# A change to a kernel

A Trainium2 kernel in raw Bass. Each change is traced through the code before it is run; then its result is given, and at the end why.

## The inputs

From the reference program:

~~~python
kernel_name = 'mk_conv_preact_d4_conv_nchw16_r4_534e66'
~~~

The reference program's inputs, by name, type and shape:

~~~text
x: float32 [8, 16, 32, 32]
L0_conv_W: float32 [4, 4, 48, 48, 3, 3]
L0_conv_b: float32 [4, 4, 48]
L1_conv_K: float32 [3, 3, 16, 16]
L3_conv_W: float32 [4, 4, 48, 48, 3, 3]
L3_conv_b: float32 [4, 4, 48]
~~~

## The kernel

This version passes the check below.

~~~python
from contextlib import ExitStack
import numpy as np
import concourse.bass as bass
from concourse import mybir
F32 = mybir.dt.float32
F16 = mybir.dt.float16
ALU = mybir.AluOpType
ACT = mybir.ActivationFunctionType
AX = mybir.AxisListType
COLS, ROWS = 4, 4
N_GRID = COLS * ROWS
C = 16
RIGHT, UP, DOWN = range(3)
IMAGES, SIDE = 8, 32
HALVES = 2
NI = IMAGES // HALVES
PAIRS = SIDE // 2
PITCH = SIDE + 2
STORED = PAIRS + 1
PIX = PAIRS * SIDE
Q = 2 * C
TAPS = 6
W_SCALE = 256.0
GN_EPS = 1e-05
BANKS = 8
T_RING = 4
W_RING = 6
RAW_RING = 3
ACT_COPIES = {1: 2, 2: 1, 3: 1}
NOT_PACKED = ((1, 0), (1, 1), (3, 1), (3, 2), (3, 3))
COPIED_COLS = (0, COLS - 1)
ORDER = sorted(((c, r) for c in range(COLS) for r in range(ROWS)), key=lambda cr: (2 * cr[0] + cr[1], cr[0]))
def streams_in(c, r):
    if c == 0:
        return [DOWN]
    return [RIGHT] + [UP] * (r < ROWS - 1) + [DOWN] * (r > 0)
def streams_out(c, r):
    if c == COLS - 1:
        return [RIGHT] if r == ROWS - 1 else [DOWN]
    return [RIGHT] + [UP] * (r > 0) + [DOWN] * (r < ROWS - 1)
def copied(c, r):
    return [DOWN] if c in COPIED_COLS and DOWN in streams_out(c, r) else []
def target(c, r, stream):
    return {RIGHT: (c + 1, r), UP: (c + 1, r - 1), DOWN: (c, r + 1)}[stream]
ONE, TWO, TWO_PACKED, THREE, THREE_PACKED = range(5)
def scheme(c, r):
    plain = (c, r) in NOT_PACKED
    return {1: ONE, 2: TWO if plain else TWO_PACKED, 3: THREE if plain else THREE_PACKED}[len(streams_in(c, r))]
def places(c, r, stream):
    ins = streams_in(c, r)
    i = ins.index(stream)
    if len(ins) == 1:
        return [(0, 0, 0), (1, 1, 0), (0, 2, 0)]
    if len(ins) == 2:
        return [(0, i, 0), (1, 2 + i, 0)]
    return [(0, i, 0), (1, i, 1)]
def products(how):
    def taps(rows, plane, first):
        return [(rows, plane, tap % 2, tap // 2, first + tap) for tap in range(TAPS)]
    if how == ONE:
        return taps(3 * Q, 0, 0)
    if how == TWO:
        return taps(4 * Q, 0, 0) + taps(2 * Q, 0, TAPS)
    if how == TWO_PACKED:
        return taps(4 * Q, 0, 0) + [(4 * Q, 1, 0, dx, TAPS + dx) for dx in range(3)]
    if how == THREE:
        return taps(3 * Q, 0, 0) + taps(3 * Q, 1, 0) + taps(3 * Q, 0, TAPS)
    return taps(4 * Q, 0, 0) + [(3 * Q, 2, off, 0, 2 * TAPS + off) for off in range(2)] + taps(4 * Q, 1, TAPS)
WEIGHTS = {
    ONE: (3 * Q, TAPS, [(slice(2 * Q, 3 * Q), slice(0, TAPS), slice(0, TAPS))]),
    TWO: (4 * Q, TAPS, [(slice(0, 2 * Q), slice(0, TAPS), slice(TAPS, 2 * TAPS))]),
    TWO_PACKED: (4 * Q, TAPS, [(slice(2 * Q * off, 2 * Q * off + 2 * Q), slice(off, TAPS, 2), slice(TAPS, TAPS + 3))
                               for off in range(2)]),
    THREE: (3 * Q, TAPS, [(slice(0, 3 * Q), slice(0, TAPS), slice(TAPS, 2 * TAPS))]),
    THREE_PACKED: (4 * Q, 2 * TAPS + 2, [(slice(3 * Q, 4 * Q), slice(0, 2 * TAPS), slice(0, 2 * TAPS)),
                                         (slice(0, 3 * Q), slice(2 * TAPS, 2 * TAPS + 2), slice(2 * TAPS, 2 * TAPS + 2))]),
}
BLOCKS = 2 * TAPS + 2
TILES = {1: 4, 2: 2, 3: 1}
PACK_BANK = 0
PACK_FAR = 4
PACK_EARLY = 2
LAG = 0
CONV = (-1, -1)
SETS = [("L0", c, r) for c, r in ORDER] + [("L1",) + CONV] + [("L3", c, r) for c, r in ORDER]
def set_shape(s):
    if s[0] == "L1":
        return 1, 1
    return len(streams_in(*s[1:])), len(streams_out(*s[1:]))
def scheme_of(s):
    return ONE if s[0] == "L1" else scheme(*s[1:])
def banks_of(n_out):
    return NI // TILES[n_out]
def program_order():
    def half(b):
        first, second = ([("cell", i, b) for i in range(n, n + N_GRID)] for n in (0, N_GRID + 1))
        return ([("norm", 0, b)] + first + [("norm", 1, b), ("conv", N_GRID, b), ("norm", 2, b), ("gates", 2, b),
                                            ("norm", 3, b)] + second)
    lead, rest = half(0), half(1)
    steps = []
    for k in range(len(lead) + LAG):
        steps += lead[k:k + 1] + (rest[k - LAG:k - LAG + 1] if k >= LAG else [])
    return steps
def product_order(program):
    found, held = [], []
    for st in program:
        n = {"norm": 2, "gates": 1, "conv": 1}.get(st[0]) or banks_of(set_shape(SETS[st[1]])[1])
        todo = [(st, k) for k in range(n)]
        if st[0] != "cell":
            held += todo
            continue
        mine = [h for h in held if h[0][2] == st[2]]
        if mine:
            found += held
            held = []
        for job in todo:
            found.append(job)
            found += held[:1]
            held = held[1:]
        found += held
        held = []
    return found + held
def build(nc, x, weights, biases, consts, out):
    with ExitStack() as ctx:
        def sb(name, shape, dt):
            return ctx.enter_context(nc.sbuf_tensor(name, shape, dt))
        def sem(name):
            return ctx.enter_context(nc.semaphore(name))
        res = sb("res", [128, HALVES, PIX], F32)
        inp = [[sb(f"inp{b}{r}", [128, NI, 2, STORED, PITCH], F16) for r in range(ROWS)] for b in range(HALVES)]
        cell_out = [[sb(f"cell_out{b}{k}", [128, NI, 2, STORED, PITCH], F16) for k in range(2)] for b in range(HALVES)]
        normed16 = [sb(f"normed16_{b}", [128, 2, STORED, PITCH], F16) for b in range(HALVES)]
        normed = [sb(f"normed{b}", [128, PIX], F32) for b in range(HALVES)]
        act_out = sb("act_out", [128, T_RING, PIX], F32)
        raw = sb("raw", [128, RAW_RING, BLOCKS * 3 * Q], F32)
        w16 = sb("w16", [128, W_RING, BLOCKS * 3 * Q], F16)
        shifts = {(b, r): sb(f"shifts{b}{r}", [3 * Q, NI, STORED, SIDE], F16) for b in range(HALVES) for r in range(1, ROWS - 1)}
        bias = sb("bias", [128, 2 * COLS * ROWS], F32)
        const = sb("const", [128, 257], F32)
        averager, partner, row_mask = const[:, 0:128], const[:, 128:256], const[:, 256:257]
        stat6 = sb("stat6", [128, HALVES, 6], F32)
        stat = sb("stat", [128, HALVES, 16], F32)
        rowsum = sb("rowsum", [128, HALVES, SIDE], F32)
        prod = sb("prod", [128, HALVES, PIX], F32)
        gate = sb("gate", [128, HALVES, PAIRS], F32)
        bank = [ctx.enter_context(nc.psum_tensor(f"bank{i}", [128, PIX], F32)) for i in range(BANKS)]
        x_loaded = [sem(f"x_loaded{b}") for b in range(HALVES)]
        consts_loaded = sem("consts_loaded")
        raw_loaded = [sem(f"raw_loaded{i}") for i in range(RAW_RING)]
        raw_scaled = sem("raw_scaled")
        raw_high = sem("raw_high")
        low_step = sem("low_step")
        weights_ready = sem("weights_ready")
        zeroed = sem("zeroed")
        sums_ready = sem("sums_ready")
        act_bank_read = sem("act_bank_read")
        dve_bank_read = sem("dve_bank_read")
        high_done = sem("high_done")
        cell_written = sem("cell_written")
        dve_step = sem("dve_step")
        stat_ready = sem("stat_ready")
        var_ready = sem("var_ready")
        root_ready = sem("root_ready")
        rowsum_ready = sem("rowsum_ready")
        split_ready = sem("split_ready")
        dve_shifted = sem("dve_shifted")
        act_shifted = sem("act_shifted")
        dve_entered = sem("dve_entered")
        act_entered = sem("act_entered")
        stored = sem("stored")
        dve_shift_done = sem("dve_shift_done")
        act_shift_done = sem("act_shift_done")
        packed_early = sem("packed_early")
        packed = sem("packed")
        dve_moved = sem("dve_moved")
        act_moved = sem("act_moved")
        moved = {(b, r, s): sem(f"moved{b}_{r}_{s}") for b in range(HALVES) for r in range(ROWS) for s in range(3)}
        program = program_order()
        order = product_order(program)
        jobs = {st: [j for j, (o, _) in enumerate(order) if o == st] for st in program}
        emptied, counts = {}, {act_bank_read: 0, dve_bank_read: 0}
        for st in program:
            signal = act_bank_read if st[0] == "cell" else dve_bank_read
            for j in jobs[st]:
                counts[signal] += 1
                emptied[j] = (signal, counts[signal])
        number = {st: len([o for o in program[:program.index(st)] if o[0] == st[0]]) for st in program}
        feeding = [st for st in program if st[0] == "norm" and st[1] != 2]
        halves = {b: [st for st in program if st[0] == "cell" and st[2] == b] for b in range(HALVES)}
        def moves(st):
            _, i, b = st
            _, c, r = SETS[i]
            outs = streams_out(c, r)
            tiles = TILES[len(outs)]
            source = cell_out[b][cell_no[st] % 2]
            each = NI // tiles
            found = []
            for s in sorted(outs, reverse=True):
                g = outs.index(s)
                tc, tr = target(c, r, s)
                if tc == COLS or s in copied(c, r):
                    continue
                together = len(streams_in(tc, tr)) == 3
                for part, quad, plane in places(tc, tr, s)[:1 if together else None]:
                    parts, planes = (slice(0, 2),) * 2 if together else (slice(part, part + 1), slice(plane, plane + 1))
                    for t in range(tiles):
                        for par in range(2):
                            p = 128 // tiles * t + Q * g + C * par
                            d = Q * quad + C * par
                            found.append((moved[b, tr, s], source[p:p + C, 0:each, parts, 0:PAIRS],
                                          inp[b][tr][d:d + C, t * each:t * each + each, planes, par:par + PAIRS]))
            return found
        def copies(st, engine):
            _, i, b = st
            _, c, r = SETS[i]
            outs = streams_out(c, r)
            tiles = TILES[len(outs)]
            each = NI // tiles
            source = cell_out[b][cell_no[st] % 2]
            found = []
            for s in copied(c, r):
                tc, tr = target(c, r, s)
                for n, (part, quad, plane) in enumerate(places(tc, tr, s)):
                    if (ACT_COPIES[len(streams_in(tc, tr))] == n) != (engine == "act"):
                        continue
                    for t in range(tiles):
                        p = 128 // tiles * t + Q * outs.index(s)
                        to = inp[b][tr][:, t * each:t * each + each, plane]
                        found.append(((to[Q * quad:Q * quad + Q, :, 1:STORED], source[p:p + Q, 0:each, part, 0:PAIRS]),
                                      (to[Q * quad:Q * quad + C], source[p:p + C, 0:each, part])))
            return found
        copiers = {"dve": (dve_shift_done, dve_moved), "act": (act_shift_done, act_moved)}
        cells = [st for st in program if st[0] == "cell"]
        cell_no = {st: n for b in range(HALVES) for n, st in enumerate(halves[b])}
        packing = [st for st in cells if scheme(*SETS[st[1]][1:]) in (TWO_PACKED, THREE_PACKED)]
        packed_at = {}
        for st in packing:
            n, (_, c, r) = program.index(st), SETS[st[1]]
            def newest(streams):
                sources = [{RIGHT: (c - 1, r), UP: (c - 1, r + 1), DOWN: (c, r - 1)}[s] for s in streams]
                return max(m for m, o in enumerate(program[:n])
                           if o[0] == "cell" and o[2] == st[2] and SETS[o[1]][1:] in sources)
            ins = streams_in(c, r)
            if len(ins) == 3:
                at = program[max(n - PACK_EARLY, newest(ins[:2]) + 2)]
                packed_at.setdefault((at, 0), []).append(("early", st))
                ins = ins[2:]
            near = newest(ins) > n - PACK_FAR
            at = program[n - (1 if near else 2)]
            soon = DOWN in ins and DOWN in copied(c, r - 1)
            packed_at.setdefault((at, 0 if soon else min(PACK_BANK, len(jobs[at]) - 1) + 1), []).append(("late", st))
        places_of = sorted(packed_at, key=lambda a: (program.index(a[0]), a[1]))
        late = [st for place in places_of for which, st in packed_at[place] if which == "late"]
        early = [st for place in places_of for which, st in packed_at[place] if which == "early"]
        pack_no = {st: n + 1 for n, st in enumerate(late)}
        early_no = {st: n + 1 for n, st in enumerate(early)}
        copying = [st for st in cells if copied(*SETS[st[1]][1:])]
        copy_no = {st: n + 1 for n, st in enumerate(copying)}
        totals = {}
        arrivals, left = {}, {}
        for st in cells:
            _, i, b = st
            _, c, r = SETS[i]
            if (c, r) != (0, 0):
                for s in streams_in(c, r):
                    arrivals[st, s] = []
                    if r and s in copied(c, r - 1) and s == DOWN:
                        above = next(o for o in halves[b] if SETS[o[1]] == (SETS[i][0], c, r - 1))
                        arrivals[st, s] += [(done, copy_no[above]) for _, done in copiers.values()]
                    else:
                        arrivals[st, s].append((moved[b, r, s], totals[b, r, s]))
            for s in streams_out(c, r):
                tc, tr = target(c, r, s)
                n = len([m for m in moves(st) if m[0] is moved[b, tr, s]]) if tc < COLS else 0
                if n:
                    totals[b, tr, s] = totals.get((b, tr, s), 0) + 16 * n
                    left.setdefault(st, []).append((moved[b, tr, s], totals[b, tr, s]))
            if st in copy_no:
                left.setdefault(st, []).extend((done, copy_no[st]) for _, done in copiers.values())
        def written(st):
            return emptied[jobs[st][-1]][1]
        block = ctx.enter_context(nc.Block())
        @block.sync
        def _(sp):
            def load_weights(i):
                rows, blocks, _ = WEIGHTS[scheme_of(SETS[i])]
                width = blocks * set_shape(SETS[i])[1] * Q
                if i >= RAW_RING:
                    sp.wait_ge(weights_ready, i - RAW_RING + 1)
                sp.dma_start(raw[0:rows, i % RAW_RING, 0:width], weights[i, 0:rows, 0:width]).then_inc(
                    raw_loaded[i % RAW_RING], 16)
            for b in range(HALVES):
                sp.dma_start(res[:, b, :], x[b]).then_inc(x_loaded[b], 16)
            sp.dma_start(const[:, :], consts).then_inc(consts_loaded, 16)
            sp.dma_start(bias[:, :], biases).then_inc(consts_loaded, 16)
            for i in range(RAW_RING):
                load_weights(i)
            ahead = RAW_RING
            for st in cells:
                sp.wait_ge(cell_written, written(st))
                for signal, source, to in moves(st):
                    sp.dma_start(to, source).then_inc(signal, 16)
                while st[2] == 0 and ahead < len(SETS) and ahead <= st[1] + RAW_RING:
                    load_weights(ahead)
                    ahead += 1
            for b in range(HALVES):
                sp.dma_start(out[b], res[:, b, :]).then_inc(stored, 16)
            sp.wait_ge(stored, 16 * HALVES)
        @block.gpsimd
        def _(pool):
            for b in range(HALVES):
                last = pool.memset(normed16[b][:, :, :, :], 0.0)
            last.then_inc(zeroed, 1)
            for b in range(HALVES):
                for r in range(ROWS):
                    pool.memset(inp[b][r][:, :, 0, 0:STORED:PAIRS, :], 0.0)
                    last = pool.memset(inp[b][r][:, :, 1, 0:STORED:PAIRS, :], 0.0)
            last.then_inc(zeroed, 1)
            for b in range(HALVES):
                for k in range(2):
                    for part in range(2):
                        pool.memset(cell_out[b][k][:, :, part, :, 0:PITCH:PITCH - 1], 0.0)
                        last = pool.memset(cell_out[b][k][:, :, part, PAIRS, 1:1 + SIDE], 0.0)
            last.then_inc(zeroed, 1)
            n_lows = 0
            for i, s in enumerate(SETS):
                rows, blocks, lows = WEIGHTS[scheme_of(s)]
                m = set_shape(s)[1] * Q
                width = blocks * m
                slot = i % W_RING
                f = raw[0:rows, i % RAW_RING, 0:width]
                pool.wait_ge(raw_loaded[i % RAW_RING], 16 * (i // RAW_RING + 1))
                if i >= W_RING:
                    kind = "conv" if SETS[i - W_RING][0] == "L1" else "cell"
                    pool.wait_ge(sums_ready, jobs[kind, i - W_RING, HALVES - 1][-1] + 1)
                if i:
                    pool.wait_ge(weights_ready, i)
                pool.tensor_scalar(f, f, W_SCALE, None, ALU.mult).then_inc(raw_scaled, 1)
                pool.wait_ge(raw_scaled, i + 1)
                pool.tensor_copy(w16[0:rows, slot, 0:width], f).then_inc(raw_high, 1)
                pool.wait_ge(raw_high, i + 1)
                f, w = (v.rearrange("p (k m) -> p k m", m=m) for v in (raw[:, i % RAW_RING, 0:blocks * m],
                                                                       w16[:, slot, 0:BLOCKS * m]))
                for n, (lanes, loaded, to) in enumerate(lows):
                    if n:
                        n_lows += 1
                        low.then_inc(low_step, 1)
                        pool.wait_ge(low_step, n_lows)
                    low = pool.tensor_tensor(w[lanes, to], f[lanes, loaded], w[lanes, loaded], ALU.subtract)
                low.then_inc(weights_ready, 1)
        @block.tensor
        def _(pe):
            def conv(st, k):
                _, i, b = st
                n_in, n_out = set_shape(SETS[i])
                m, tiles = n_out * Q, TILES[n_out]
                r = 0 if st[0] == "conv" else SETS[i][2]
                steps = products(scheme_of(SETS[i]))
                j = jobs[st][k]
                for n, (rows, plane, off, dx, block_no) in enumerate(steps):
                    if k == 0 and st in pack_no and plane == 1 and steps[n - 1][1] != 1:
                        pe.wait_ge(packed, pack_no[st])
                    for t in range(tiles):
                        p, image = 128 // tiles * t, t * len(jobs[st]) + k
                        source = shifts[b, r][0:rows, image] if plane == 2 else inp[b][r][0:rows, image, plane]
                        last = pe.matmul(bank[j % BANKS][p:p + m, :],
                                         w16[0:rows, i % W_RING, block_no * m:block_no * m + m],
                                         source[:, off:off + PAIRS, dx:dx + SIDE],
                                         start=n == 0, stop=n == len(steps) - 1)
                last.then_inc(sums_ready, 1)
            pe.wait_ge(consts_loaded, 32)
            for j, (st, k) in enumerate(order):
                kind, i, b = st
                if j >= BANKS:
                    pe.wait_ge(*emptied[j - BANKS])
                if kind == "norm":
                    pe.wait_ge(stat_ready, 2 * number[st] + k + 1)
                    pe.matmul(bank[j % BANKS][:, 0:1], averager, stat[:, b, 4 * k:4 * k + 1],
                              start=True, stop=True).then_inc(sums_ready, 1)
                elif kind == "gates":
                    pe.wait_ge(rowsum_ready, number[st] + 1)
                    pe.matmul(bank[j % BANKS][:, 0:SIDE], partner, rowsum[:, b, :],
                              start=True, stop=True).then_inc(sums_ready, 1)
                else:
                    if k == 0:
                        pe.wait_ge(zeroed, 2)
                        pe.wait_ge(weights_ready, i + 1)
                        if kind == "conv" or SETS[i][1:] == (0, 0):
                            n = feeding.index(("norm", {0: 0, N_GRID: 1, N_GRID + 1: 3}[i], b)) + 1
                            pe.wait_ge(dve_entered, n)
                            pe.wait_ge(act_entered, n)
                        else:
                            for s in streams_in(*SETS[i][1:]):
                                for signal, count in arrivals[st, s]:
                                    pe.wait_ge(signal, count)
                            if st in early_no:
                                pe.wait_ge(packed_early, early_no[st])
                    conv(st, k)
        def enter(eng, copy, st, shares, shifted, entered):
            b, n = st[2], feeding.index(st)
            eng.wait_ge(split_ready, n + 1)
            for part, quad in shares:
                for j in range(NI):
                    last = copy(inp[b][0][Q * quad:Q * quad + Q, j, 0, 1:STORED, :],
                                normed16[b][Q * j:Q * j + Q, part, 0:PAIRS, :])
            last.then_inc(shifted, 1)
            eng.wait_ge(shifted, n + 1)
            for part, quad in shares:
                for j in range(NI):
                    last = copy(inp[b][0][Q * quad:Q * quad + C, j, 0, :, :],
                                normed16[b][Q * j:Q * j + C, part, :, :])
            last.then_inc(entered, 1)
        def copy_streams(eng, copy, name, st):
            if st not in copy_no:
                return
            shift_done, done = copiers[name]
            todo = copies(st, name)
            eng.wait_ge(cell_written, written(st))
            for (to, source), _ in todo:
                last = copy(to, source)
            last.then_inc(shift_done, 1)
            eng.wait_ge(shift_done, copy_no[st])
            for _, (to, source) in todo:
                last = copy(to, source)
            last.then_inc(done, 1)
        @block.scalar
        def _(act):
            act.wait_ge(consts_loaded, 32)
            act.wait_ge(zeroed, 2)
            n = 0
            for st in program:
                kind, i, b = st
                if kind == "norm":
                    act.wait_ge(var_ready, number[st] + 1)
                    act.activation(stat[:, b, 6:7], stat[:, b, 5:6], ACT.Sqrt).then_inc(root_ready, 1)
                    if st in feeding:
                        enter(act, act.copy, st, [(0, 2)], act_shifted, act_entered)
                elif kind == "cell":
                    _, c, r = SETS[i]
                    p = 3 * Q if set_shape(SETS[i])[1] == 3 else 128
                    col = (0 if i < N_GRID else N_GRID) + c * ROWS + r
                    for j in jobs[st]:
                        act.wait_ge(sums_ready, j + 1)
                        if n >= T_RING:
                            act.wait_ge(cell_written, n - T_RING + 1)
                        act.activation(act_out[0:p, n % T_RING, :], bank[j % BANKS][0:p, :], ACT.Relu,
                                       bias=bias[0:p, col:col + 1], scale=1.0 / W_SCALE).then_inc(act_bank_read, 1)
                        n += 1
                    copy_streams(act, act.copy, "act", st)
        @block.vector
        def _(dve):
            done = [0]
            def step(ins):
                done[0] += 1
                ins.then_inc(dve_step, 1)
                dve.wait_ge(dve_step, done[0])
            def norm(st):
                _, n, b = st
                s = [stat[:, b, k:k + 1] for k in range(16)]
                mean_job, var_job = jobs[st]
                if n == 0:
                    dve.wait_ge(x_loaded[b], 16)
                step(dve.bn_stats(stat6[:, b, :], res[:, b, :]))
                dve.bn_aggr(stat[:, b, 0:2], stat6[:, b, :]).then_inc(stat_ready, 1)
                dve.wait_ge(sums_ready, mean_job + 1)
                step(dve.tensor_copy(s[3], bank[mean_job % BANKS][:, 0:1]))
                dve.tensor_tensor(s[2], s[0], bank[mean_job % BANKS][:, 0:1], ALU.subtract).then_inc(dve_bank_read, 1)
                dve.wait_ge(dve_bank_read, emptied[mean_job][1])
                dve.scalar_tensor_tensor(s[4], s[2], s[2], s[1], ALU.mult, ALU.add).then_inc(stat_ready, 1)
                dve.wait_ge(sums_ready, var_job + 1)
                dve.tensor_copy(s[11], bank[var_job % BANKS][:, 0:1]).then_inc(dve_bank_read, 1)
                dve.wait_ge(dve_bank_read, emptied[var_job][1])
                dve.tensor_scalar(s[5], s[11], GN_EPS, None, ALU.add).then_inc(var_ready, 1)
                dve.wait_ge(var_ready, number[st] + 1)
                dve.wait_ge(root_ready, number[st] + 1)
                step(dve.reciprocal(s[7], s[6]))
                step(dve.scalar_tensor_tensor(s[8], s[5], s[7], s[6], ALU.mult, ALU.add))
                step(dve.tensor_scalar(s[9], s[8], 0.5, None, ALU.mult))
                step(dve.reciprocal(s[10], s[9]))
                step(dve.tensor_scalar(normed[b][:, :], res[:, b, :], s[3], s[10], ALU.subtract, ALU.mult))
            def split(st):
                b = st[2]
                t = normed[b][:, :].rearrange("p (a x) -> p a x", a=PAIRS)
                high = normed16[b][:, 0, 0:PAIRS, 1:1 + SIDE]
                dve.wait_ge(zeroed, 2)
                step(dve.tensor_copy(high, t))
                dve.tensor_tensor(normed16[b][:, 1, 0:PAIRS, 1:1 + SIDE], t, high, ALU.subtract).then_inc(split_ready, 1)
            def conv_add(st):
                b, j = st[2], jobs[st][0]
                y = bank[j % BANKS][:, :].rearrange("p (a x) -> p a x", a=PAIRS)
                r = res[:, b, :].rearrange("p (a x) -> p a x", a=PAIRS)
                dve.wait_ge(sums_ready, j + 1)
                step(dve.scalar_tensor_tensor(r[:, 0:PAIRS - 1, 0:SIDE - 1], y[:, 0:PAIRS - 1, 0:SIDE - 1],
                                              1.0 / W_SCALE, r[:, 0:PAIRS - 1, 0:SIDE - 1], ALU.mult, ALU.add))
                dve.scalar_tensor_tensor(r[:, PAIRS - 1, 0:SIDE - 1], y[:, PAIRS - 1, 0:SIDE - 1], row_mask,
                                         r[:, PAIRS - 1, 0:SIDE - 1], ALU.mult, ALU.add).then_inc(dve_bank_read, 1)
                dve.wait_ge(dve_bank_read, emptied[j][1])
            def gates(st):
                b, j = st[2], jobs[st][0]
                t = normed[b][:, :].rearrange("p (a x) -> p a x", a=PAIRS)
                pr = prod[:, b, :].rearrange("p (a x) -> p a x", a=PAIRS)
                dve.tensor_reduce(rowsum[:, b, :], t.rearrange("p a x -> p x a"), AX.X, ALU.add).then_inc(rowsum_ready, 1)
                dve.wait_ge(sums_ready, j + 1)
                total = bank[j % BANKS][:, 0:SIDE].unsqueeze(1).broadcast_to([128, PAIRS, SIDE])
                dve.tensor_tensor(pr, t, total, ALU.mult).then_inc(dve_bank_read, 1)
                dve.wait_ge(dve_bank_read, emptied[j][1])
                step(dve.tensor_reduce(gate[:, b, :], pr, AX.X, ALU.add))
                dots = gate[:, b, :].unsqueeze(2).broadcast_to([128, PAIRS, SIDE])
                step(dve.scalar_tensor_tensor(pr, dots, 0.0, t, ALU.is_gt, ALU.mult))
                step(dve.tensor_tensor(res[:, b, :], res[:, b, :], prod[:, b, :], ALU.add))
            def pack(at, bank_no):
                for which, st in packed_at.get((at, bank_no), []):
                    _, i, b = st
                    r = SETS[i][2]
                    to = inp[b][r]
                    ins = streams_in(*SETS[i][1:])
                    waits = ins[:2] if which == "early" else ins[-1:] if len(ins) == 3 else ins
                    for s in waits:
                        for signal, count in arrivals[st, s]:
                            dve.wait_ge(signal, count)
                    if which == "early":
                        for dx in range(3):
                            dve.tensor_copy(shifts[b, r][Q * dx:Q * dx + Q], to[0:Q, :, 0, :, dx:dx + SIDE])
                        dve.tensor_copy(to[3 * Q:4 * Q, :, 0], to[Q:2 * Q, :, 0]).then_inc(packed_early, 1)
                    elif len(ins) == 3:
                        dve.tensor_copy(to[3 * Q:4 * Q, :, 1], to[2 * Q:3 * Q, :, 0]).then_inc(packed, 1)
                    else:
                        for off in range(2):
                            last = dve.tensor_copy(to[2 * Q * off:2 * Q * off + 2 * Q, :, 1, 0:PAIRS],
                                                   to[0:2 * Q, :, 0, off:off + PAIRS])
                        last.then_inc(packed, 1)
            def cell(st):
                _, i, b = st
                last_cell = SETS[i][1:] == (COLS - 1, ROWS - 1)
                p = 3 * Q if set_shape(SETS[i])[1] == 3 else 128
                n = cell_no[st]
                if n >= 2:
                    for signal, count in left.get(halves[b][n - 2], []):
                        dve.wait_ge(signal, count)
                if n < 2:
                    dve.wait_ge(zeroed, 3)
                for k, j in enumerate(jobs[st]):
                    pack(st, k)
                    m = emptied[j][1] - 1
                    t = act_out[0:p, m % T_RING, :]
                    dve.wait_ge(act_bank_read, m + 1)
                    if last_cell:
                        dve.tensor_tensor(res[:, b, :], res[:, b, :], t, ALU.add).then_inc(cell_written, 1)
                        dve.wait_ge(cell_written, m + 1)
                    else:
                        t = t.rearrange("p (a x) -> p a x", a=PAIRS)
                        high = cell_out[b][n % 2][0:p, k, 0, 0:PAIRS, 1:1 + SIDE]
                        low = cell_out[b][n % 2][0:p, k, 1, 0:PAIRS, 1:1 + SIDE]
                        dve.tensor_copy(high, t).then_inc(high_done, 1)
                        highs[0] += 1
                        dve.wait_ge(high_done, highs[0])
                        dve.tensor_tensor(low, t, high, ALU.subtract).then_inc(cell_written, 1)
                pack(st, len(jobs[st]))
                copy_streams(dve, dve.tensor_copy, "dve", st)
            highs = [0]
            for st in program:
                if st[0] == "norm":
                    norm(st)
                    if st in feeding:
                        split(st)
                        enter(dve, dve.tensor_copy, st, [(0, 0), (1, 1)], dve_shifted, dve_entered)
                elif st[0] == "gates":
                    gates(st)
                elif st[0] == "conv":
                    conv_add(st)
                else:
                    cell(st)
    return nc
def to_lanes(x):
    v = x.reshape(HALVES, NI, C, PAIRS, 2, SIDE).transpose(0, 1, 4, 2, 3, 5)
    return np.ascontiguousarray(v.reshape(HALVES, 128, PIX))
def from_lanes(v):
    v = v.reshape(HALVES, NI, 2, C, PAIRS, SIDE).transpose(0, 1, 3, 4, 2, 5)
    return np.ascontiguousarray(v.reshape(IMAGES, C, SIDE, SIDE))
def weight_set(w, outs, how):
    n_in = w.shape[1] // C
    v = np.zeros((n_in, 2, C, 3, 2, len(outs), 2, C), w.dtype)
    for g, o in enumerate(outs):
        part = w[o * C:o * C + C].reshape(C, n_in, C, 3, 3)
        for off in range(2):
            for p_in in range(2):
                for p_out in range(2):
                    ky = 2 * off - p_in - p_out + 1
                    if 0 <= ky < 3:
                        v[:, p_in, :, :, off, g, p_out, :] = part[:, :, :, ky, :].transpose(1, 2, 3, 0)
    m = len(outs) * Q
    v = v.reshape(n_in * Q, TAPS * m)
    if how == THREE_PACKED:
        a = np.concatenate([v, v[Q:2 * Q]])
        b = np.concatenate([v, v[2 * Q:3 * Q]])
        shifts = v[0:Q].reshape(Q, 3, 2 * m).transpose(1, 0, 2).reshape(3 * Q, 2 * m)
        c = np.concatenate([shifts, np.zeros((Q, 2 * m), w.dtype)])
        return np.concatenate([a, b, c], axis=1)
    return np.concatenate([v] * {ONE: 3, TWO: 2, TWO_PACKED: 2, THREE: 1}[how])
def kernel(x, L0_conv_W, L0_conv_b, L1_conv_K, L3_conv_W, L3_conv_b):
    import concourse.bacc as bacc
    from concourse.bass_utils import run_bass_kernel_spmd
    x, k1 = np.asarray(x), np.asarray(L1_conv_K)
    grids = {"L0": (np.asarray(L0_conv_W), np.asarray(L0_conv_b)), "L3": (np.asarray(L3_conv_W), np.asarray(L3_conv_b))}
    weights = np.zeros((len(SETS), 128, BLOCKS * 3 * Q), np.float32)
    biases = np.zeros((128, 2 * N_GRID), np.float32)
    for i, (layer, c, r) in enumerate(SETS):
        n_in, n_out = set_shape(SETS[i])
        if layer == "L1":
            w = k1.reshape(C, 3, 3, C).transpose(3, 0, 1, 2)
            outs = [0]
        else:
            outs = streams_out(c, r)
            w = grids[layer][0][c, r][:, :n_in * C]
            lanes = np.stack([grids[layer][1][c, r].reshape(3, C)[o] for o in outs])
            lanes = np.repeat(lanes[:, None], 2, axis=1).reshape(-1)
            lanes = np.tile(lanes, TILES[n_out])
            biases[:len(lanes), (0 if layer == "L0" else N_GRID) + c * ROWS + r] = lanes
        v = weight_set(w, outs, scheme_of(SETS[i]))
        weights[i, :v.shape[0], :v.shape[1]] = v
    lane = np.arange(128)
    image, parity, channel = lane // Q, lane // C % 2, lane % C
    same_image = image[:, None] == image[None, :]
    same_group = same_image & (channel[:, None] // 2 == channel[None, :] // 2)
    partners = same_image & (channel[:, None] % 8 == channel[None, :] % 8) & (channel[:, None] != channel[None, :])
    consts = np.zeros((128, 257), np.float32)
    consts[:, 0:128] = np.where(same_group, 0.25, 0.0)
    consts[:, 128:256] = np.where(partners, 1.0, 0.0)
    consts[:, 256] = np.where(parity == 0, 1.0 / W_SCALE, 0.0)
    arrays = {"x_in": to_lanes(x), "weights_in": weights, "biases_in": biases, "consts_in": consts}
    nc = bacc.Bacc("TRN2", target_bir_lowering=False, num_devices=1)
    args = [nc.dram_tensor(n, a.shape, F32, kind="ExternalInput").ap() for n, a in arrays.items()]
    out = nc.dram_tensor("x_out", (HALVES, 128, PIX), F32, kind="ExternalOutput").ap()
    build(nc, *args, out)
    result = run_bass_kernel_spmd(nc, [arrays], core_ids=[0])
    return from_lanes(result.results[0]["x_out"])
~~~

## The check

Each version is built for the chip and then run in the instruction-level simulator with its race detector on. The run must end, and the outputs must be finite and agree with the reference within bounds. A version can fail by a data race, a semaphore race, a deadlock, NaN or inf, wrong values, a read of memory that it has not written, or a refusal by the build. The simulator fills memory that was never written with NaN and refuses most reads of bytes that still belong to an earlier tile. The race detector takes semaphore waits and drains, with what follows from them, as order. Queue order serves between TensorE's matmuls and transposes, except in the row-tile case below; on another engine it does not order a compute instruction's write after an earlier compute instruction's read, whatever the distance. It also counts as data races, when nothing orders them, two engines on one PSUM bank and 32-partition quadrant, reads included; two matmuls from different row tiles of one tiling mode into one bank and quadrant; and two Pool instructions in which different Q7 cores both read or both write the same 16 partitions, the cores being counted from each operand's start partition. A wait on an engine's compute instruction covers its earlier compute instructions. Most reads of SBUF or PSUM bytes last written under another tensor's name are refused, padding included.

## Change 1, to the kernel above

~~~diff
--- before.py
+++ after.py
@@ -80,7 +80,6 @@
 PACK_BANK = 0
 PACK_FAR = 4
 PACK_EARLY = 2
-LAG = 0
 CONV = (-1, -1)
 SETS = [("L0", c, r) for c, r in ORDER] + [("L1",) + CONV] + [("L3", c, r) for c, r in ORDER]
 def set_shape(s):
@@ -91,35 +90,13 @@
     return ONE if s[0] == "L1" else scheme(*s[1:])
 def banks_of(n_out):
     return NI // TILES[n_out]
+BOTH = None
 def program_order():
-    def half(b):
-        first, second = ([("cell", i, b) for i in range(n, n + N_GRID)] for n in (0, N_GRID + 1))
-        return ([("norm", 0, b)] + first + [("norm", 1, b), ("conv", N_GRID, b), ("norm", 2, b), ("gates", 2, b),
-                                            ("norm", 3, b)] + second)
-    lead, rest = half(0), half(1)
-    steps = []
-    for k in range(len(lead) + LAG):
-        steps += lead[k:k + 1] + (rest[k - LAG:k - LAG + 1] if k >= LAG else [])
-    return steps
-def product_order(program):
-    found, held = [], []
-    for st in program:
-        n = {"norm": 2, "gates": 1, "conv": 1}.get(st[0]) or banks_of(set_shape(SETS[st[1]])[1])
-        todo = [(st, k) for k in range(n)]
-        if st[0] != "cell":
-            held += todo
-            continue
-        mine = [h for h in held if h[0][2] == st[2]]
-        if mine:
-            found += held
-            held = []
-        for job in todo:
-            found.append(job)
-            found += held[:1]
-            held = held[1:]
-        found += held
-        held = []
-    return found + held
+    first, second = ([("cell", i, b) for i in range(n, n + N_GRID) for b in range(HALVES)] for n in (0, N_GRID + 1))
+    return ([("norm", 0, BOTH)] + first + [("norm", 1, BOTH)] + [("conv", N_GRID, b) for b in range(HALVES)] +
+            [("norm", 2, BOTH), ("gates", 2, BOTH), ("norm", 3, BOTH)] + second)
+def jobs_of(st):
+    return {"norm": 2, "gates": 1, "conv": 1}.get(st[0]) or banks_of(set_shape(SETS[st[1]])[1])
 def build(nc, x, weights, biases, consts, out):
     with ExitStack() as ctx:
         def sb(name, shape, dt):
@@ -130,7 +107,7 @@
         inp = [[sb(f"inp{b}{r}", [128, NI, 2, STORED, PITCH], F16) for r in range(ROWS)] for b in range(HALVES)]
         cell_out = [[sb(f"cell_out{b}{k}", [128, NI, 2, STORED, PITCH], F16) for k in range(2)] for b in range(HALVES)]
         normed16 = [sb(f"normed16_{b}", [128, 2, STORED, PITCH], F16) for b in range(HALVES)]
-        normed = [sb(f"normed{b}", [128, PIX], F32) for b in range(HALVES)]
+        normed = sb("normed", [128, HALVES, PIX], F32)
         act_out = sb("act_out", [128, T_RING, PIX], F32)
         raw = sb("raw", [128, RAW_RING, BLOCKS * 3 * Q], F32)
         w16 = sb("w16", [128, W_RING, BLOCKS * 3 * Q], F16)
@@ -139,7 +116,10 @@
         const = sb("const", [128, 257], F32)
         averager, partner, row_mask = const[:, 0:128], const[:, 128:256], const[:, 256:257]
         stat6 = sb("stat6", [128, HALVES, 6], F32)
-        stat = sb("stat", [128, HALVES, 16], F32)
+        own = sb("own", [128, HALVES, 2], F32)
+        mean, offset, share, var4, root, inverse, better, scale = (
+            sb(name, [128, HALVES], F32) for name in
+            ("mean", "offset", "share", "var4", "root", "inverse", "better", "scale"))
         rowsum = sb("rowsum", [128, HALVES, SIDE], F32)
         prod = sb("prod", [128, HALVES, PIX], F32)
         gate = sb("gate", [128, HALVES, PAIRS], F32)
@@ -162,7 +142,8 @@
         var_ready = sem("var_ready")
         root_ready = sem("root_ready")
         rowsum_ready = sem("rowsum_ready")
-        split_ready = sem("split_ready")
+        high_split = sem("high_split")
+        low_split = sem("low_split")
         dve_shifted = sem("dve_shifted")
         act_shifted = sem("act_shifted")
         dve_entered = sem("dve_entered")
@@ -176,7 +157,7 @@
         act_moved = sem("act_moved")
         moved = {(b, r, s): sem(f"moved{b}_{r}_{s}") for b in range(HALVES) for r in range(ROWS) for s in range(3)}
         program = program_order()
-        order = product_order(program)
+        order = [(st, k) for st in program for k in range(jobs_of(st))]
         jobs = {st: [j for j, (o, _) in enumerate(order) if o == st] for st in program}
         emptied, counts = {}, {act_bank_read: 0, dve_bank_read: 0}
         for st in program:
@@ -184,8 +165,9 @@
             for j in jobs[st]:
                 counts[signal] += 1
                 emptied[j] = (signal, counts[signal])
-        number = {st: len([o for o in program[:program.index(st)] if o[0] == st[0]]) for st in program}
-        feeding = [st for st in program if st[0] == "norm" and st[1] != 2]
+        norms = [st for st in program if st[0] == "norm"]
+        feeds = {0: 0, 1: N_GRID, 3: N_GRID + 1}
+        entries = [(i, b) for i in feeds.values() for b in range(HALVES)]
         halves = {b: [st for st in program if st[0] == "cell" and st[2] == b] for b in range(HALVES)}
         def moves(st):
             _, i, b = st
@@ -374,42 +356,43 @@
                 if j >= BANKS:
                     pe.wait_ge(*emptied[j - BANKS])
                 if kind == "norm":
-                    pe.wait_ge(stat_ready, 2 * number[st] + k + 1)
-                    pe.matmul(bank[j % BANKS][:, 0:1], averager, stat[:, b, 4 * k:4 * k + 1],
+                    pe.wait_ge(stat_ready, 2 * i + k + 1)
+                    pe.matmul(bank[j % BANKS][:, 0:HALVES], averager, share[:, :] if k else own[:, :, 0],
                               start=True, stop=True).then_inc(sums_ready, 1)
                 elif kind == "gates":
-                    pe.wait_ge(rowsum_ready, number[st] + 1)
-                    pe.matmul(bank[j % BANKS][:, 0:SIDE], partner, rowsum[:, b, :],
+                    pe.wait_ge(rowsum_ready, 1)
+                    pe.matmul(bank[j % BANKS][:, 0:HALVES * SIDE], partner, rowsum[:, :, :].rearrange("p b x -> p (b x)"),
                               start=True, stop=True).then_inc(sums_ready, 1)
                 else:
                     if k == 0:
                         pe.wait_ge(zeroed, 2)
                         pe.wait_ge(weights_ready, i + 1)
-                        if kind == "conv" or SETS[i][1:] == (0, 0):
-                            n = feeding.index(("norm", {0: 0, N_GRID: 1, N_GRID + 1: 3}[i], b)) + 1
-                            pe.wait_ge(dve_entered, n)
-                            pe.wait_ge(act_entered, n)
-                        else:
+                        if (i, b) not in entries:
                             for s in streams_in(*SETS[i][1:]):
                                 for signal, count in arrivals[st, s]:
                                     pe.wait_ge(signal, count)
                             if st in early_no:
                                 pe.wait_ge(packed_early, early_no[st])
+                    if (i, b) in entries:
+                        n = NI * entries.index((i, b)) + TILES[set_shape(SETS[i])[1]] * (k + 1)
+                        pe.wait_ge(dve_entered, n)
+                        pe.wait_ge(act_entered, n)
                     conv(st, k)
-        def enter(eng, copy, st, shares, shifted, entered):
-            b, n = st[2], feeding.index(st)
-            eng.wait_ge(split_ready, n + 1)
-            for part, quad in shares:
-                for j in range(NI):
+        def enter(eng, copy, i, b, shares, shifted, entered):
+            n = entries.index((i, b))
+            tiles = TILES[set_shape(SETS[i])[1]]
+            images = [t * (NI // tiles) + k for k in range(NI // tiles) for t in range(tiles)]
+            for j in images:
+                for part, quad in shares:
                     last = copy(inp[b][0][Q * quad:Q * quad + Q, j, 0, 1:STORED, :],
                                 normed16[b][Q * j:Q * j + Q, part, 0:PAIRS, :])
-            last.then_inc(shifted, 1)
-            eng.wait_ge(shifted, n + 1)
-            for part, quad in shares:
-                for j in range(NI):
+                last.then_inc(shifted, 1)
+            for k, j in enumerate(images):
+                eng.wait_ge(shifted, NI * n + k + 1)
+                for part, quad in shares:
                     last = copy(inp[b][0][Q * quad:Q * quad + C, j, 0, :, :],
                                 normed16[b][Q * j:Q * j + C, part, :, :])
-            last.then_inc(entered, 1)
+                last.then_inc(entered, 1)
         def copy_streams(eng, copy, name, st):
             if st not in copy_no:
                 return
@@ -431,10 +414,12 @@
             for st in program:
                 kind, i, b = st
                 if kind == "norm":
-                    act.wait_ge(var_ready, number[st] + 1)
-                    act.activation(stat[:, b, 6:7], stat[:, b, 5:6], ACT.Sqrt).then_inc(root_ready, 1)
-                    if st in feeding:
-                        enter(act, act.copy, st, [(0, 2)], act_shifted, act_entered)
+                    act.wait_ge(var_ready, i + 1)
+                    act.activation(root[:, :], var4[:, :], ACT.Sqrt).then_inc(root_ready, 1)
+                    if i in feeds:
+                        for b in range(HALVES):
+                            act.wait_ge(high_split, entries.index((feeds[i], b)) + 1)
+                            enter(act, act.copy, feeds[i], b, [(0, 2)], act_shifted, act_entered)
                 elif kind == "cell":
                     _, c, r = SETS[i]
                     p = 3 * Q if set_shape(SETS[i])[1] == 3 else 128
@@ -455,36 +440,55 @@
                 ins.then_inc(dve_step, 1)
                 dve.wait_ge(dve_step, done[0])
             def norm(st):
-                _, n, b = st
-                s = [stat[:, b, k:k + 1] for k in range(16)]
+                n = st[1]
                 mean_job, var_job = jobs[st]
-                if n == 0:
-                    dve.wait_ge(x_loaded[b], 16)
-                step(dve.bn_stats(stat6[:, b, :], res[:, b, :]))
-                dve.bn_aggr(stat[:, b, 0:2], stat6[:, b, :]).then_inc(stat_ready, 1)
+                for b in range(HALVES):
+                    if n == 0:
+                        dve.wait_ge(x_loaded[b], 16)
+                    last = dve.bn_stats(stat6[:, b, :], res[:, b, :])
+                step(last)
+                for b in range(HALVES):
+                    last = dve.bn_aggr(own[:, b, :], stat6[:, b, :])
+                last.then_inc(stat_ready, 1)
                 dve.wait_ge(sums_ready, mean_job + 1)
-                step(dve.tensor_copy(s[3], bank[mean_job % BANKS][:, 0:1]))
-                dve.tensor_tensor(s[2], s[0], bank[mean_job % BANKS][:, 0:1], ALU.subtract).then_inc(dve_bank_read, 1)
+                dve.tensor_copy(mean[:, :], bank[mean_job % BANKS][:, 0:HALVES])
+                dve.tensor_tensor(offset[:, :], own[:, :, 0], bank[mean_job % BANKS][:, 0:HALVES],
+                                  ALU.subtract).then_inc(dve_bank_read, 1)
                 dve.wait_ge(dve_bank_read, emptied[mean_job][1])
-                dve.scalar_tensor_tensor(s[4], s[2], s[2], s[1], ALU.mult, ALU.add).then_inc(stat_ready, 1)
+                for b in range(HALVES):
+                    last = dve.scalar_tensor_tensor(share[:, b:b + 1], offset[:, b:b + 1], offset[:, b:b + 1],
+                                                    own[:, b, 1:2], ALU.mult, ALU.add)
+                last.then_inc(stat_ready, 1)
                 dve.wait_ge(sums_ready, var_job + 1)
-                dve.tensor_copy(s[11], bank[var_job % BANKS][:, 0:1]).then_inc(dve_bank_read, 1)
+                dve.tensor_scalar(var4[:, :], bank[var_job % BANKS][:, 0:HALVES], GN_EPS, 0.25,
+                                  ALU.add, ALU.mult).then_inc(dve_bank_read, 1)
                 dve.wait_ge(dve_bank_read, emptied[var_job][1])
-                dve.tensor_scalar(s[5], s[11], GN_EPS, None, ALU.add).then_inc(var_ready, 1)
-                dve.wait_ge(var_ready, number[st] + 1)
-                dve.wait_ge(root_ready, number[st] + 1)
-                step(dve.reciprocal(s[7], s[6]))
-                step(dve.scalar_tensor_tensor(s[8], s[5], s[7], s[6], ALU.mult, ALU.add))
-                step(dve.tensor_scalar(s[9], s[8], 0.5, None, ALU.mult))
-                step(dve.reciprocal(s[10], s[9]))
-                step(dve.tensor_scalar(normed[b][:, :], res[:, b, :], s[3], s[10], ALU.subtract, ALU.mult))
-            def split(st):
-                b = st[2]
-                t = normed[b][:, :].rearrange("p (a x) -> p a x", a=PAIRS)
+                dve.sem_inc(var_ready, 1)
+                dve.wait_ge(root_ready, n + 1)
+                step(dve.reciprocal(inverse[:, :], root[:, :]))
+                for b in range(HALVES):
+                    last = dve.scalar_tensor_tensor(better[:, b:b + 1], var4[:, b:b + 1], inverse[:, b:b + 1],
+                                                    root[:, b:b + 1], ALU.mult, ALU.add)
+                step(last)
+                step(dve.reciprocal(scale[:, :], better[:, :]))
+                for b in range(HALVES):
+                    ins = dve.tensor_scalar(normed[:, b, :], res[:, b, :], mean[:, b:b + 1], scale[:, b:b + 1],
+                                            ALU.subtract, ALU.mult)
+                    if n in feeds:
+                        step(ins)
+                        split(n, b)
+                if n not in feeds:
+                    step(ins)
+            def split(n, b):
+                e = entries.index((feeds[n], b)) + 1
+                t = normed[:, b, :].rearrange("p (a x) -> p a x", a=PAIRS)
                 high = normed16[b][:, 0, 0:PAIRS, 1:1 + SIDE]
                 dve.wait_ge(zeroed, 2)
-                step(dve.tensor_copy(high, t))
-                dve.tensor_tensor(normed16[b][:, 1, 0:PAIRS, 1:1 + SIDE], t, high, ALU.subtract).then_inc(split_ready, 1)
+                dve.tensor_copy(high, t).then_inc(high_split, 1)
+                dve.wait_ge(high_split, e)
+                dve.tensor_tensor(normed16[b][:, 1, 0:PAIRS, 1:1 + SIDE], t, high, ALU.subtract).then_inc(low_split, 1)
+                dve.wait_ge(low_split, e)
+                enter(dve, dve.tensor_copy, feeds[n], b, [(0, 0), (1, 1)], dve_shifted, dve_entered)
             def conv_add(st):
                 b, j = st[2], jobs[st][0]
                 y = bank[j % BANKS][:, :].rearrange("p (a x) -> p a x", a=PAIRS)
@@ -496,18 +500,28 @@
                                          r[:, PAIRS - 1, 0:SIDE - 1], ALU.mult, ALU.add).then_inc(dve_bank_read, 1)
                 dve.wait_ge(dve_bank_read, emptied[j][1])
             def gates(st):
-                b, j = st[2], jobs[st][0]
-                t = normed[b][:, :].rearrange("p (a x) -> p a x", a=PAIRS)
-                pr = prod[:, b, :].rearrange("p (a x) -> p a x", a=PAIRS)
-                dve.tensor_reduce(rowsum[:, b, :], t.rearrange("p a x -> p x a"), AX.X, ALU.add).then_inc(rowsum_ready, 1)
+                j = jobs[st][0]
+                t, pr = ([v[:, b, :].rearrange("p (a x) -> p a x", a=PAIRS) for b in range(HALVES)]
+                         for v in (normed, prod))
+                for b in range(HALVES):
+                    last = dve.tensor_reduce(rowsum[:, b, :], t[b].rearrange("p a x -> p x a"), AX.X, ALU.add)
+                last.then_inc(rowsum_ready, 1)
                 dve.wait_ge(sums_ready, j + 1)
-                total = bank[j % BANKS][:, 0:SIDE].unsqueeze(1).broadcast_to([128, PAIRS, SIDE])
-                dve.tensor_tensor(pr, t, total, ALU.mult).then_inc(dve_bank_read, 1)
+                for b in range(HALVES):
+                    total = bank[j % BANKS][:, b * SIDE:b * SIDE + SIDE].unsqueeze(1).broadcast_to([128, PAIRS, SIDE])
+                    last = dve.tensor_tensor(pr[b], t[b], total, ALU.mult)
+                last.then_inc(dve_bank_read, 1)
                 dve.wait_ge(dve_bank_read, emptied[j][1])
-                step(dve.tensor_reduce(gate[:, b, :], pr, AX.X, ALU.add))
-                dots = gate[:, b, :].unsqueeze(2).broadcast_to([128, PAIRS, SIDE])
-                step(dve.scalar_tensor_tensor(pr, dots, 0.0, t, ALU.is_gt, ALU.mult))
-                step(dve.tensor_tensor(res[:, b, :], res[:, b, :], prod[:, b, :], ALU.add))
+                for b in range(HALVES):
+                    last = dve.tensor_reduce(gate[:, b, :], pr[b], AX.X, ALU.add)
+                step(last)
+                for b in range(HALVES):
+                    dots = gate[:, b, :].unsqueeze(2).broadcast_to([128, PAIRS, SIDE])
+                    last = dve.scalar_tensor_tensor(pr[b], dots, 0.0, t[b], ALU.is_gt, ALU.mult)
+                step(last)
+                for b in range(HALVES):
+                    last = dve.tensor_tensor(res[:, b, :], res[:, b, :], prod[:, b, :], ALU.add)
+                step(last)
             def pack(at, bank_no):
                 for which, st in packed_at.get((at, bank_no), []):
                     _, i, b = st
@@ -561,9 +575,6 @@
             for st in program:
                 if st[0] == "norm":
                     norm(st)
-                    if st in feeding:
-                        split(st)
-                        enter(dve, dve.tensor_copy, st, [(0, 0), (1, 1)], dve_shifted, dve_entered)
                 elif st[0] == "gates":
                     gates(st)
                 elif st[0] == "conv":
~~~

### Trace

1. The hunks in order.
- `LAG` and `product_order` go. `program_order` now emits one norm and one gates step for both halves, and keeps a conv per half. `order` is plain program order.
- `normed` becomes one [128, 2, 512] tensor. `stat` is replaced by `own` and eight [128, 2] tensors.
- `split_ready` becomes `high_split` and `low_split`.
- `number` and `feeding` become `feeds` and `entries`.
- PE: two-column norm matmuls, a 64-column gates matmul, and per-product entry waits.
- `enter`: signals per image.
- ACT: one Sqrt, then `enter` per half.
- DVE: `norm`, `split` and `gates` handle both halves.

2. Program and lookups. The program is norm 0, cells (0,b0), (0,b1) and so on, norm 1, conv b0, conv b1, norm 2, gates, norm 3, cells. Cells alternate halves, as they did with LAG 0. Packing uses distances such as `program[n - 2]`. For (1,2) the newest early source is (0,3); `newest + 2` is (1,1) of the same half, and `n - PACK_EARLY` is that same step. Both are cell steps, so `pack(at, ...)` is reached. Pool's key `jobs[kind, i - W_RING, HALVES - 1]` still exists for conv and cells, since both keep b. Only norm and gates carry `BOTH`, and their code does not index with it. No stale use of `number`, `feeding` or `stat` remains in the replaced hunks.

3. Could plain product order deadlock? Jobs 0 and 1 are norm 0; jobs 2 and 3 are cell (0,0) of b0. PE waits `stat_ready` 1, and DVE posts it after both `bn_aggr`. `sums_ready` 1 releases DVE to post 2. PE job 1 follows, and `sums_ready` 2 leads to `var4`. DVE then posts `var_ready` 1, ACT posts `root_ready` 1, and DVE normalizes and enters. Job 2 waits for entries that DVE and ACT make before their own cell steps. In the middle, DVE finishes all cells, norm 1 and both entries, then waits for conv in `conv_add`. PE's conv needs those entries. `emptied[j - BANKS]` counts rise in program order on each reader, which is the order in which ACT and DVE serve them. The last norm needs `stat_ready` 2*3+2 = 8, and four norms post eight. There is no cycle.

4. Entry counts: does PE read an image before it is in? `entries` is (0,0), (0,1), (16,0), (16,1), (17,0), (17,1). Set (0,0) has two outputs, so tiles = 2 with two jobs. `images` is 0, 2, 1, 3. PE for k = 0 reads `t * len(jobs[st]) + k` = 0, 2 after count 2; for k = 1 it reads 1, 3 after count 4. Conv has tiles = 4, one job and images 0 to 3; entry 2 waits 8 + 4 = 12. The last entry, index 5, waits 20 + 4 = 24 in all, and six entries post 24 on each engine. PE may run on images 0 and 2 while DVE writes 1 and 3; `inp[b][0][0:rows, image, plane]` is disjoint per image. The counts match.

5. Inside `enter`, the second copy overwrites half the lanes of the first. Image k's second copies follow `eng.wait_ge(shifted, NI * n + k + 1)`. That increment rides on the last share of image k, in the same image order, and a wait covers earlier instructions of the engine. The semaphores are incremented by one engine each; the Trainium skill's PSUM page calls the ScalarE and VectorE queues strict FIFO, so a given count names one instruction. `entered` comes on the last second copy of each image. Closed.

6. The split handshake. ACT's share is `(0, 2)`, part 0 only, so `high_split` suffices: it rides on the copy into part 0. DVE's low subtraction reads high and writes part 1, which ACT does not touch. DVE waits `low_split` before copying part 1. Padding of `normed16` is zeroed by Pool, and both engines wait `zeroed` 2. Reuse: norm 1 overwrites `normed16` only after `sums_ready` values that follow PE's waits on `act_entered` for entries 0 and 1. Norm 3 comes after `conv_add`, which follows entries 2 and 3. Old readers of `inp[b][0]` are PE products covered by the same waits. Ordered.

7. Small statistics. `mean` and `offset` are waited through `dve_bank_read`, with `mean` covered as the earlier instruction. `own` is read after `sums_ready`, which follows `stat_ready` on the last `bn_aggr`. Both `share` columns precede the second `stat_ready`. `var4` is written with `dve_bank_read` and waited on; then comes `dve.sem_inc(var_ready, 1)`. Can that increment pass the write? The same page warns that a sequencer increment alone does not signal completion. Here `dve.wait_ge(dve_bank_read, emptied[var_job][1])` stands before it, so the write is complete. `root` reaches DVE through `root_ready`.

8. Reuse across norms. `stat6`: the next `bn_stats` follows PE's use of the earlier `bn_aggr` result. `var4`: ACT's read ended at `root_ready`, DVE's at `step(last)`. `root` is rewritten by ACT only after the next `var_ready`, past DVE's stepped reads. `mean` and `scale` are last read by normalizations that are stepped, or by the norm 2 pair whose second is stepped and covers the first. `normed` of norm 1 was read by the splits, waited by `low_split`; of norm 2 by gates, whose product is stepped. Closed.

9. Arithmetic. `var4` = v/4, `root` = sqrt(v)/2, `better` = var4/root + root = sqrt(v), `scale` = 1/sqrt(v). This equals the old Newton step with its halving folded in. `share` = offset² + own variance, per half.

10. Gates. The rearranged `rowsum` is 64 contiguous columns, and half b reads columns 32b to 32b+31, matching the matmul output. `rowsum_ready` rides on the second reduction. Bank reads signal on the second product; that wait also orders `pr` before the reductions. `step(last)` separates reading `pr`, rewriting it and adding into `res`. Norm 3 begins after the last step. The generator unpacks into two lists, `t` and `pr`.

11. Operands. The strided `own[:, :, 0]` is an fp32 [128, 2] moving operand; the matmul writes two fp32 PSUM columns, within one bank. DVE instructions take at most one PSUM tensor (`own` with bank, `t` with `total`), and those that take one all start at partition 0. Banks are reused only after `emptied`, so no two engines share one at once. SBUF growth is negative or trivial.

12. Weighing: no step leaves an unordered access or an unmet count. The riskiest new access is PE reading half of the images of `inp[b][0]` while the others are still being copied; `pe.wait_ge(dve_entered, n)` with its ACT twin closes it. Some residue lies in the bare `sem_inc`. The forecast is a pass.

Verdict before the run: it passes the check (chance of passing: 88 in 100).

### Result

The version passed the check.

## Why change 1 passed

A near version failed with a data race:

~~~text
RaceCondition: Single-core race (core 0)
READ(inp00) without proper synchronization with prior op WRITE(inp00) which is Activation instruction #8, but this READ is only synchronized with Activation instructions through #6.
Prior Instruction I-4423 : ACT TensorCopy wait:S[act_shifted]>=3 out=[dt.float16@inp00_set+298248:[[4624, 16], [1, 578]]] in=[dt.float16@normed16_0_set+73984:[[1156, 16], [1, 578]]]  update:S[act_entered]++1
[cut]
~~~

From that version to this one:

~~~diff
--- before.py
+++ after.py
@@ -375,5 +375,5 @@
                                 pe.wait_ge(packed_early, early_no[st])
                     if (i, b) in entries:
-                        n = NI * entries.index((i, b)) + (NI if kind == "conv" else k + 1)
+                        n = NI * entries.index((i, b)) + TILES[set_shape(SETS[i])[1]] * (k + 1)
                         pe.wait_ge(dve_entered, n)
                         pe.wait_ge(act_entered, n)
@@ -381,11 +381,13 @@
         def enter(eng, copy, i, b, shares, shifted, entered):
             n = entries.index((i, b))
-            for j in range(NI):
+            tiles = TILES[set_shape(SETS[i])[1]]
+            images = [t * (NI // tiles) + k for k in range(NI // tiles) for t in range(tiles)]
+            for j in images:
                 for part, quad in shares:
                     last = copy(inp[b][0][Q * quad:Q * quad + Q, j, 0, 1:STORED, :],
                                 normed16[b][Q * j:Q * j + Q, part, 0:PAIRS, :])
                 last.then_inc(shifted, 1)
-            for j in range(NI):
-                eng.wait_ge(shifted, NI * n + j + 1)
+            for k, j in enumerate(images):
+                eng.wait_ge(shifted, NI * n + k + 1)
                 for part, quad in shares:
                     last = copy(inp[b][0][Q * quad:Q * quad + C, j, 0, :, :],
~~~

The riskiest place is the per-product wait on entries. `conv` on PE reads image `t * len(jobs[st]) + k`, so for (0, 0), with two outputs, `TILES` is 2 and there are two jobs: product 0 reads images 0 and 2, product 1 reads 1 and 3. This version fills images in `images` order 0, 2, 1, 3 and waits for `TILES[set_shape(SETS[i])[1]] * (k + 1)`, that is 2 and then 4, on both `dve_entered` and `act_entered`. A count of 2 therefore means images 0 and 2 are complete.

The near version filled 0, 1, 2, 3 and waited for `k + 1`. Product 0 then waited for a single image and read image 2 unprotected. Its message names the ACT copy with `wait:S[act_shifted]>=3` and `update:S[act_entered]++1` on `inp00`: the third image, index 2, of entry 0. The read was synchronized only through Activation #6, the prior write being #8. The reader's line is cut; PE's product 0 is the likely reader.

The deciding rule, from the check: order comes from semaphore waits and drains, with what follows from them, and a wait on an engine's compute instruction covers it and its earlier compute instructions, not that engine's later ones.

On a chip. No chip run of this version is shown, and a pass in the simulator leaves that open.

The trace in hindsight. Step 4 decided it: it recounted the image order 0, 2, 1, 3 against the images each product reads and the waits 2 and 4, with conv at 12 and the last entry at 24. Those recounts hold. Step 6 names only PE products as old readers of `inp[b][0]` and leaves out DVE's `pack`, which reads it for the packed cells (2, 0) and (3, 0); PE's wait on `packed` puts those reads before the same `sums_ready` counts, so the step's conclusion stands. The pass settles, for the simulator, the doubt over the bare `dve.sem_inc(var_ready, 1)` left in step 12: the completed wait on `dve_bank_read` stands before it. The split handshake and merged bank reads of steps 6, 7 and 10 also raised no race there.

To carry over. When a wait on a whole buffer is cut into counted parts, list which parts each consumer reads and check that the producer's order puts all of those within the count waited for.
